# A change to a kernel

A Trainium2 kernel in raw Bass. Each change is traced through the code before it is run; then its result is given, and at the end why.

## The inputs

From the reference program:

~~~python
kernel_name = 'mk_adaln_ffn_d1_seqx_r2_ff45a4'
~~~

The reference program's inputs, by name, type and shape:

~~~text
x: float32 [32, 128, 2048]
cond_128: float32 [32, 128]
fside_S_0: float32 [128]
L0_cond_weight: float32 [128, 32, 9]
L0_cond_c_weight: float32 [128, 128]
L0_ffn_gate: float32 [8, 16]
L0_ffn_kernel: float32 [2048, 2048]
L0_ffn_bias: float32 [2048]
L0_ffn_lora_A: float32 [16, 32, 2048]
L0_ffn_lora_B: float32 [16, 2048, 32]
L0_ffn_lora_A_shared: float32 [32, 2048]
L0_ffn_lora_B_shared: float32 [2048, 32]
~~~

## The kernel

This version passes the check below. Parts that the changes do not touch are left out, as marked.

~~~python
from contextlib import ExitStack
import concourse.bass as bass
from concourse import mybir
F32 = mybir.dt.float32
F32R = mybir.dt.float32r
ALU = mybir.AluOpType
AX_X = mybir.AxisListType.X
P = 128
NS, CH, L = 32, 128, 2048
GR, TAPS = 4, 9
GC = CH // GR
S4 = 4
WIN = 16
HALF = L // 2
# ... lines 15 to 20 left out
NP = NS // 2
# ... lines 22 to 24 left out
QS = NP // 2
# ... lines 26 to 39 left out
ADD_E1, ADD_U2, ADD_L11, ADD_P5, ADD_P5B, ADD_U3_21, ADD_L21, ADD_U3B, ADD_L22, ADD_L12 = range(1, 11)
ADDS = (("E1", 0, 0, None), ("U2", 0, 1, None), (EV_L11, 0, 0, ADD_E1), (EV_P5, 0, 1, ADD_U2), (EV_P5, 1, 1, None),
        ("U3", 1, 0, None), (EV_L21, 1, 0, ADD_U3_21), ("U3", 1, 1, ADD_P5B), (EV_L22, 1, 1, ADD_U3B),
        (EV_L12, 0, 1, ADD_P5))
NADD = len(ADDS)
LAST_ADD = ((ADD_L11, 0, 0), (ADD_L21, 1, 0), (ADD_L22, 1, 1), (ADD_L12, 0, 1))
# ... lines 46 to 53 left out
def build(nc, x, cond, conv_bias, conv_w, c_weight, gate, W, ffn_bias, lora_A, lora_B, lora_As, lora_Bs, out):
# ... lines 55 to 65 left out
    T4_d, T5_d, T6_d, T7_d = (dram(n, (NCH, P, HALF)) for n in ("T4", "T5", "T6", "T7"))
    V4_d, V5_d, V6_d, V7_d = (dram(n, (NCH // 2, P, 512)) for n in ("V4", "V5", "V6", "V7"))
    Z4_d, Z5_d, Z6_d, Z7_d = (dram(n, (NCH // 2, P, 512)) for n in ("Z4", "Z5", "Z6", "Z7"))
    A11_d, A12_d, A22_d = (dram(n, (NP, P, HALF)) for n in ("A11", "A12", "A22"))
    A21_d, S1_d = (dram(n, (NP, P, HALF)) for n in ("A21", "S1"))
    E1_d, U2_d, U3_d, U4_d = (dram(n, (NP, P, HALF)) for n in ("E1", "U2", "U3", "U4"))
    with ExitStack() as ctx:
        def sb(name, shape, dt=F32):
            return ctx.enter_context(nc.sbuf_tensor(name, shape, dt))
        def sem(name):
            return ctx.enter_context(nc.semaphore(name))
        w_hi = sb("w_hi", [P, SLOTS, HALF], F32R)
        w_lo = sb("w_lo", [P, SLOTS, HALF], F32R)
        y_t = sb("y_t", [P, 2, NCH, 2, P], F32R)
        st = sb("st", [P, 4, HALF])
        g = sb("g", [P, 8, HALF])
# ... lines 82 to 86 left out
        b_raw = sb("b_raw", [P, HALF])
        b_hi = sb("b_hi", [P, HALF], F32R)
        b_two = sb("b_two", [P, HALF], F32R)
# ... lines 90 to 105 left out
        W_v = W.rearrange("(w t) (c m) -> c t w m", t=WIN, m=HALF)
# ... lines 107 to 117 left out
        other = [x_raw[:, b * HALF:(b + 1) * HALF] for b in range(2)]
# ... lines 119 to 131 left out
        conv_place = [(xh_flat[:, k * HALF:(k + 1) * HALF], xl_flat[:, k * HALF:(k + 1) * HALF]) for k in range(2)] + [
            (cw_flat[:, 0:HALF], cw_flat[:, HALF:2 * HALF])]
# ... lines 134 to 136 left out
        y_part = [cw_flat[:, 2 * HALF:3 * HALF].rearrange("p (c h o) -> p c h o", h=2, o=P)] + [
# ... lines 138 to 146 left out
        part_src = [{"a11": y[0][:, 0:512], "a12": y[0][:, 512:HALF], "a21": y[1][:, 0:512], "a22": y[1][:, 512:HALF],
                     "S1": s_one, "S3": s_one, "S2": s_two, "S4": s_two} for y in pass_y]
        def second(t, v4, v5, v6, v7):
            return [t[0:4][:, :, 0:512], t[4:8][:, :, 0:512], v4, v6, v5, v7, t[4:8][:, :, 512:HALF]]
# ... lines 151 to 153 left out
        pass_out = [[g[:, 6], g[:, 0]], [g[:, 7], g[:, 1]]]
        bias_rows = [x_raw[:, 0:HALF], g[:, 5]]
# ... lines 156 to 244 left out
        x0_lo = sem("x0_lo")
        xq_act = sem("xq_act")
        xq_dve = sem("xq_dve")
        x_hi_ready = sem("x_hi_ready")
        x_lo_ready = sem("x_lo_ready")
        cb_in = [sem("cb_in0"), sem("cb_in1")]
        conv_done = sem("conv_done")
        y_evac = sem("y_evac")
        y_added = sem("y_added")
        yc_out = [sem("yc_out0"), sem("yc_out1")]
        a1_in = [sem("a1_in0"), sem("a1_in1")]
        s1_ready = sem("s1_ready")
        s2_ready = sem("s2_ready")
        other_in = [sem("other_in0"), sem("other_in1")]
        diff_ready = sem("diff_ready")
        s_out = [sem("s_out0"), sem("s_out1")]
        y_in = [sem("y_in0"), sem("y_in1")]
        y_hi_ready = sem("y_hi_ready")
        y_lo_ready = sem("y_lo_ready")
        a_in = sem("a_in")
        as_hi_ready = sem("as_hi_ready")
        a_hi_ready = sem("a_hi_ready")
        a_lo_ready = sem("a_lo_ready")
        ax_done = sem("ax_done")
        ax_upper = sem("ax_upper")
        ax_both = sem("ax_both")
        ax_sum = sem("ax_sum")
        ax_ready = sem("ax_ready")
        ax_hi_ready = sem("ax_hi_ready")
        ax_lo_ready = sem("ax_lo_ready")
        part_out = sem("part_out")
        axp_in = sem("axp_in")
        axs_out = [sem("axs_out0"), sem("axs_out1")]
        ax1_out = sem("ax1_out")
        axj_in = [sem("axj_in0"), sem("axj_in1")]
        axd_ready = sem("axd_ready")
        axd_hi_ready = sem("axd_hi_ready")
        axd_lo_ready = sem("axd_lo_ready")
        axd_out = sem("axd_out")
        axs_in = [sem("axs_in0"), sem("axs_in1")]
        b_in = sem("b_in")
        bsh_in = sem("bsh_in")
        b_hi_ready = sem("b_hi_ready")
        b_lo_ready = sem("b_lo_ready")
        sums_ready = sem("sums_ready")
        pass_ev = sem("pass_ev")
        pass_res = [sem("pass_res0"), sem("pass_res1")]
        pass_copied = sem("pass_copied")
        pass_u = sem("pass_u")
        pass_added = sem("pass_added")
        main_done = sem("main_done")
        lora_done = sem("lora_done")
        evac_act = sem("evac_act")
        evac_dve = sem("evac_dve")
# ... lines 299 to 304 stand in the diff
        u4_out = [sem("u4_out0"), sem("u4_out1")]
        def x_split_wait(eng, v):
            if v == 0:
                eng.wait_ge(x0_lo, GR)
            else:
                eng.wait_ge(x_lo_ready, 2 * v)
        def back(u):
            return u if u < 4 * NP else u - NP
        def evac_no(u):
            return back(u) - NP
        def phase_of(r):
            return 4 if r < QS else 6
        def first_pair(r):
            return phase_of(r) * NP + 2 * (r % QS)
        def y_no(u):
            return u if u < 4 * NP else u + 3 * NP
        def part_no(r, e):
            return 4 * NP + 8 * r + e if r < QS else 9 * NP + 7 * (r - QS) + e
        def part_nos(r, what):
            return part_no(r, PARTS[phase_of(r)].index(what))
        def w_no(f, c):
            return {4: 4 * NCH, 5: 4 * NCH + 14, 6: 5 * NCH + 14}.get(f, NCH * f) + c
        def t_no(f, c):
            return {4: 4 * NCH, 5: 4 * NCH + 12, 6: 5 * NCH + 12}.get(f, NCH * f) + c
        def t_free(f, c):
            n = t_no(f, c)
            return n - 3 if n < 4 * NCH + 16 else n - 1
        def w_slot(f, c):
            return last_slot[c] if f == 5 else (NCH * f + c) % SLOTS
        def pair_stage(F, n):
            return st[:, t_no(F, n) % 4] if n < 12 else xres[n % 2]
        def xres_no(u):
            return u % NP // 2 + (NP // 2 + 2 if u // NP == 5 else 1)
        def has_conv(u):
            return u < NU and u // NP in (0, 2)
        def conv_index(u):
            return u % NP + (NP if u // NP == 2 else 0)
        def outer_apart(v):
            return v not in (0, 1, NP, NP + 1)
        def added_index(v):
            return v - 2 if v < NP else v - 4
        def conv_sample(v):
            return 2 * (v % NP) + v // NP
        def y_index(u):
            return u - NP if u // NP == 1 else u - 2 * NP
        def next_x(u):
            if u in (2 * NP - 3, 2 * NP - 2):
                return NP if u == 2 * NP - 3 else None
            return conv_index(u + 2) if has_conv(u + 2) else None
        def lora_index(u):
            return LORA_PHASES.index(u // NP) * NP + u % NP
        def ax_index(u):
            return AX_PHASES.index(u // NP) * NP + u % NP
        def final_index(u):
# ... lines 359 to 363 left out
        def in_lora(u):
            return 0 <= u < NU and u // NP in LORA_PHASES
        def in_ax(u):
            return 0 <= u < NU and u // NP in AX_PHASES
        def early(u):
            return 0 <= u < NU and u // NP in (0, 2, 3)
        block = ctx.enter_context(nc.Block())
        @block.sync
        def _(sp):
            def load_x(v):
                if v == 1:
                    sp.wait_ge(q0_act, GR)
                    sp.wait_ge(q0_dve, GR)
                else:
                    sp.wait_ge(xq_act, v - 1)
                    sp.wait_ge(xq_dve, v - 1)
                if v == NP:
                    sp.wait_ge(bias_ready, 1)
                sp.dma_start(x_raw[:], x[conv_sample(v)]).then_inc(x_in, 16)
            def load_ctx(v):
                if v >= 2:
                    sp.wait_ge(y_evac, 4 * (v - 1))
                n = conv_sample(v)
                sp.dma_start(ctx_bias[:, v % 2, :], ctx_d[n:n + 1, :].to_broadcast([P, CH])).then_inc(cb_in[v % 2], 16)
            def load_lora_A(k):
                if k == 1:
                    sp.wait_ge(as_done, 1)
                elif k >= 2:
                    sp.wait_ge(w_lo_ready, 2 + 2 * k)
                sp.dma_start(la_raw[k], lora_A[:, k * R8:(k + 1) * R8, :]).then_inc(la_in[k], 16)
            def load_lora_B(q):
                sp.dma_start(lora_B_raw.rearrange("p (n r) -> p n r", r=RANK),
                             lora_B.rearrange("n (q p) r -> q p n r", p=P)[q]).then_inc(lb_raw_in, 16)
            def load_t(f, c):
                n = t_no(f, c)
                if n >= 4:
                    sp.wait_ge(w_lo_ready, t_free(f, c))
                if f == 2 and c == 0:
                    sp.wait_ge(form_out, 64 * NCH)
                sp.dma_start(st[:, n % 4], T_SRC[f][c]).then_inc(t_in[n % 4], 16)
            def load_pair(F, n):
                i, j = divmod(n, 2)
                if n < 12:
                    sp.wait_ge(w_lo_ready, t_free(F, n))
                elif F == 4:
                    sp.wait_ge(s_out[0], 16 * NP)
                    sp.wait_ge(pre_added, NP)
                else:
                    sp.wait_ge(pre_added, 2 * NP + n - 13)
                sp.wait_ge(form_out, 64 * (NCH + (4 if F == 4 else 8)))
                sp.dma_start(pair_stage(F, n).rearrange("p (c m) -> p c m", m=512),
                             PAIR_SRC[F][i][2 * j:2 * j + 2].rearrange("c p m -> p c m")
                             ).then_inc(t_in[t_no(F, n) % 4] if n < 12 else xres_in[n % 2], 16)
            def load_pass_out(r, j):
# ... lines 418 to 425 stand in the diff
                    sp.wait_ge(s1_ready, NP)
                    sp.wait_ge(yc_out[0], 16 * NV)
                    sp.wait_ge(yc_out[1], 16 * NV)
                    sp.wait_ge(stage_out[1], stores - 16 + 16 * q)
# ... lines 430 to 435 stand in the diff
                q, u = r % QS, first_pair(r) + j
                if r == 1:
                    sp.wait_ge(diff_ready, NP)
                else:
                    sp.wait_ge(y_lo_ready, part_no(r - 1, 0))
                    sp.wait_ge(sums_ready, 4 * (r - 1))
                sp.wait_ge(y_in[j], 16 * (y_index(u) // 2))
                sp.dma_start(pass_y[q % 2][j], (A22_d if r < QS else A12_d)[u % NP]).then_inc(y_in[j], 16)
            def load_pass_ax(r, j):
                q, u = r - QS, first_pair(r)
                if q == 0:
                    sp.wait_ge(lora_done, 2 * NP - 1 + j)
                elif q == 1:
                    sp.wait_ge(ax_done, 4 * NP)
                else:
                    sp.wait_ge(pass_ev, EVS * (r - 2) + (EV_L12, EV_L22)[j])
                sp.wait_ge(axd_out, 16 * NP)
                sp.wait_ge(axs_in[j], 16 * ((u - 5 * NP) // 2))
                sp.dma_start(pass_ax[q % 2][j].bitcast(F32), axs_d[2 * q + j]).then_inc(axs_in[j], 16)
            def load_two_ax(q, j):
                p = 2 * q + j
                if q >= 1:
                    sp.wait_ge(ax_ready, 3 * NP + p - 1)
                    sp.wait_ge(axd_lo_ready, p - 1)
                elif j == 0:
                    sp.wait_ge(ax_ready, 3 * NP)
                else:
                    sp.wait_ge(y_evac, 4 * NV)
                sp.wait_ge(part_out, 16 * (NP + p + 1))
                sp.wait_ge(ax1_out, 16 * NP)
                sp.dma_start(axp_two[j], part_2[p]).then_inc(axj_in[j], 16)
                sp.dma_start(axd_two[j], ax_first[p]).then_inc(axj_in[j], 16)
            def store_two_ax(q, j):
                p = 2 * q + j
                sp.wait_ge(ax_lo_ready, NP + p + 1)
                sp.dma_start(axs_2[p], ax_words[:, j]).then_inc(axs_out[j], 16)
            def store_two_axd(q, j):
                p = 2 * q + j
# ... lines 474 to 484 stand in the diff
                if ax_index(u) >= 1:
                    sp.wait_ge(a_lo_ready, ax_index(u) // 2)
                if f in (0, 1) and b == 0:
                    sp.wait_ge(amix_out[f], 16 * 2)
                sp.dma_start(a_raw[:], mixed_A[1 if f in (1, 4) else 0][:, b].rearrange("p k n -> p (k n)")
                             ).then_inc(a_in, 16)
            def load_y(u):
                f, p, b = u // NP, u % NP, u % 2
                if f == 1:
                    sp.wait_ge(yc_out[1], 16 * (p + 1))
                    if p < 2:
                        sp.wait_ge(form_out, 64 * NCH)
                elif f == 3 and p < 2:
                    sp.wait_ge(s2_ready, NP - 1 + p)
                elif f == 4:
                    sp.wait_ge(yc_out[1], 16 * (NP + p + 1))
                elif f == 5:
                    sp.wait_ge(s_out[0], 16 * (p + 1))
                elif f == 6:
                    sp.wait_ge(s_out[1], 16 * NP)
                if f == 5 and p < 2:
                    sp.wait_ge(y_lo_ready, part_no(QS - 1, 0))
                    sp.wait_ge(sums_ready, 4 * (QS - 1))
                elif u - 2 >= NP and (f != 3 or p >= 2):
                    sp.wait_ge(y_lo_ready, y_no(u - 2) + 1)
                src = {1: A12_d, 3: A11_d, 4: A22_d, 5: S1_d, 6: A12_d}[f]
                sp.dma_start(y_in_buf[b], src[p]).then_inc(y_in[b], 16)
            def load_other(u):
                p, b = u % NP, u % 2
                sp.wait_ge(yc_out[0], 16 * (NP + p + 1))
                if p < 2:
                    sp.wait_ge(xq_act, NV - 1)
                    sp.wait_ge(xq_dve, NV - 1)
                else:
                    sp.wait_ge(diff_ready, p - 1)
                sp.dma_start(other[b], A21_d[p]).then_inc(other_in[b], 16)
            def load_stage(u):
                f, p, b = u // NP, u % NP, u % 2
                if f == 5 and p < 2:
                    sp.wait_ge(stage_out[0], 16 * 2 * NP + 32 * (QS - 1 + p))
                else:
                    sp.wait_ge(stage_out[b], 16 * (u // 2 + (NP // 2 if f == 5 else 0)))
                src = {1: E1_d, 2: E1_d, 3: U2_d, 5: U3_d}[f]
                sp.dma_start(stage[b], src[p]).then_inc(stage_in[b], 16)
            def load_xres(u):
                f, p, b = u // NP, u % NP, u % 2
                n = lora_index(u)
                if p >= 2:
                    sp.wait_ge(pre_added, n - 1)
                elif f == 1:
                    sp.wait_ge(form_out, 64 * NCH)
                else:
                    sp.wait_ge(w_lo_ready, w_no(4, 13) + 1)
                    if p == 1:
                        sp.wait_ge(bias_ready, 2)
                sample = 2 * p + (1 if f == 5 else 0)
                cols = slice(0, HALF) if f == 1 else slice(HALF, L)
                sp.dma_start(xres[b], x[sample][:, cols]).then_inc(xres_in[b], 16)
            def load_b(u):
                f, b = u // NP, u % NP // 2
                n = b_index(u)
                cols = slice(0, HALF) if f in (1, 4) else slice(HALF, L)
# ... lines 547 to 560 left out
            def load_bias(half):
# ... lines 562 to 566 left out
                row = ffn_bias.rearrange("(a m) -> a m", a=1)[:, half * HALF:(half + 1) * HALF]
                for rows in (R2, R2 + RANK):
                    sp.dma_start(bias_rows[half][rows:rows + 1], row).then_inc(bias_in, 16)
            def load_u2(u):
# ... lines 571 to 573 left out
                else:
                    sp.wait_ge(stage_out[1], 16 * 2 * NP + 32 * (QS - 1 + p))
# ... lines 576 to 584 left out
            def store_stage(u):
# ... lines 586 to 590 left out
                dst = {0: E1_d[p], 1: out[2 * p][:, 0:HALF], 2: U2_d[p], 3: U3_d[p], 5: out[2 * p + 1][:, HALF:L]}[f]
                sp.dma_start(dst, stage[b]).then_inc(stage_out[b], 16)
# ... lines 593 to 736 left out
            load_pass_out(0, 0)
            load_pair(4, 11)
            store_stage(4 * NP - 1)
            for r in range(QS):
                more = r + 1 < QS
                if r >= 1:
                    for n in range(1, 4):
                        store_pass(r - 1, n)
                if more:
                    load_a(first_pair(r + 1))
                    for j in range(2):
                        load_pass_y(r + 1, j)
                    load_b(first_pair(r + 1))
                else:
                    for j in range(2):
                        load_y(5 * NP + j)
                    load_b(5 * NP)
                if 2 <= r < 6:
                    load_t(5, r - 2)
                if r == 1:
                    load_bias(1)
                if more:
                    for j in range(2):
                        load_pass_out(r + 1, j)
                else:
                    load_t(5, 4)
                    load_t(5, 5)
                    load_xres(5 * NP)
                store_two_ax(r, 0)
                store_two_axd(r, 0)
                if more:
                    load_two_ax(r + 1, 0)
                else:
                    load_t(5, 6)
                    load_stage(5 * NP)
                    load_u2(5 * NP)
                store_two_ax(r, 1)
                store_pass(r, 0)
                if not more:
                    load_t(5, 7)
                store_two_axd(r, 1)
                if more:
                    load_two_ax(r + 1, 1)
            for n in range(1, 4):
                store_pass(QS - 1, n)
            for u in range(5 * NP, QU):
                step(u)
            load_b(QU)
            load_pair(6, 10)
            load_pass_ax(QS, 0)
            load_pass_out(QS, 1)
            load_pass_out(QS, 0)
            load_pair(6, 11)
            load_pass_ax(QS, 1)
# ... lines 791 to 799 stand in the diff
                    for j in range(2):
                        load_pass_ax(r + 1, j)
                if r == QS:
                    sp.wait_ge(evac_u, NP)
                    sp.dma_start(U4_d[NP - 1], u2_buf[1]).then_inc(u4_out[1], 16)
                    store_stage(QU - 1)
                if more:
# ... lines 807 to 818 stand in the diff
            V = nc.gpsimd
            V.memset(ident[:], 0.0).then_inc(id_ready, 1)
            pool.wait_ge(id_ready, 1)
            V.affine_select(out=ident[:], in_=ident[:], compare_op=ALU.not_equal, fill=1.0, base=0,
                            pattern=[[-1, P]], channel_multiplier=1).then_inc(id_ready, 1)
            for j in range(NCH):
                if j == 0:
                    pool.wait_ge(aturn_done, 2 * 4)
                    pool.wait_ge(amix_out[0], 16 * 2)
                else:
                    pool.wait_ge(form_out, 64 * j)
                for i, quarter in enumerate((B11, B12, B21, B22)):
                    V.dma_start(g[:, 2 + i], quarter[j]).then_inc(form_in, 16)
                for i, (buf, dst) in enumerate(((5, T7_d), (3, T5_d), (2, T6_d), (4, T4_d))):
                    pool.wait_ge(form_done, 4 * j + i + 1)
                    V.dma_start(dst[j], g[:, buf]).then_inc(form_out, 16)
            b11, b12, b21, b22 = (xq_flat[:, k * 512:(k + 1) * 512] for k in range(4))
            def combine(i, c, src, dst):
                n = NCH + 4 * i + c
                pool.wait_ge(form_out, 64 * n)
                V.dma_start(xq_flat[:, 0:HALF], src[c]).then_inc(form_in, 16)
                V.dma_start(xq_flat[:, HALF:2 * HALF], src[c + 4]).then_inc(form_in, 16)
                pool.wait_ge(form_in, 64 * NCH + 32 * (4 * i + c + 1))
                V.tensor_tensor(b22, b22, b12, ALU.subtract).then_inc(form_done, 1)
                V.tensor_tensor(b12, b12, b11, ALU.subtract).then_inc(form_done, 1)
                pool.wait_ge(form_done, 4 * n + 2)
                V.tensor_tensor(b11, b22, b11, ALU.add).then_inc(form_done, 1)
                pool.wait_ge(form_done, 4 * n + 3)
                V.tensor_tensor(b21, b21, b11, ALU.subtract).then_inc(form_done, 1)
                pool.wait_ge(form_done, 4 * n + 4)
                for buf, to in zip((b22, b12, b11, b21), dst):
                    V.dma_start(to[c], buf).then_inc(form_out, 16)
            pool.wait_ge(x_lo_ready, 2 * (NP - 1))
            pool.wait_ge(pre_added, 4)
            for c in range(NCH // 2):
                combine(0, c, T4_d, (Z7_d, Z5_d, Z6_d, Z4_d))
            pool.wait_ge(form_out, 64 * (NCH + 4))
            V.memset(x_q[:, :, :, 0:1], 0.0).then_inc(edge_zero, 1)
            V.memset(x_q[:, :, :, XW - 1:XW], 0.0).then_inc(edge_zero, 1)
            pool.wait_ge(y_lo_ready, 2 * NP)
            for p in range(NP):
                pool.wait_ge(s2_ready, p + 1)
                V.dma_start(A12_d[p], s2_buf, accum_op=ALU.add).then_inc(s_out[1], 16)
            pool.wait_ge(x_lo_ready, 2 * (NV - 1))
            pool.wait_ge(diff_ready, 4)
            for c in range(NCH // 2):
                combine(1, c, B22, (V7_d, V5_d, V6_d, V4_d))
            for r in range(2 * QS):
                for j in range(2):
                    u = first_pair(r) + j
                    sample, c0 = (2 * (u % NP) + 1, 0) if r < QS else (2 * (u % NP), HALF)
                    pool.wait_ge(stage_in[j], 16 * ((u - NP) // 2 + 1))
                    if r >= 1:
                        pool.wait_ge(pass_added, NADD * (r - 1) + (ADD_E1, ADD_P5B)[j])
                    V.dma_start(pass_out[r % 2][j], x[sample][:, c0:c0 + HALF], accum_op=ALU.add).then_inc(pass_res[j], 16)
        @block.scalar
        def _(act):
            A = nc.scalar
            def split_t(f, c):
                n = t_no(f, c)
                act.wait_ge(t_in[n % 4], 16 * (n // 4 + 1))
                if f == 5:
                    act.wait_ge(pass_ev, EVS * (QS - 1) + (EV_P1, EV_P1, EV_P2, EV_P6, EV_P6, EV_P5, EV_P5, EV_P7)[c])
                elif f >= 2 and c < 3:
                    act.wait_ge(main_done, NP * (f - 1))
                elif f >= 1 and c >= 3:
                    act.wait_ge(w_used, 5 * (f - 1) + c - 2)
                A.copy(w_hi[:, w_slot(f, c)], st[:, n % 4]).then_inc(w_hi_ready, 1)
            def split_pair(F, n):
                if n < 12:
                    act.wait_ge(t_in[t_no(F, n) % 4], 16 * (t_no(F, n) // 4 + 1))
                else:
                    act.wait_ge(xres_in[n % 2], 16 * (NP // 2 + 1 if F == 4 else NP + 2))
                if n < 6:
                    if F == 6:
                        act.wait_ge(pass_ev, EVS * QS)
                    elif n < 3:
                        act.wait_ge(main_done, 3 * NP)
                    else:
                        act.wait_ge(conv_done, 4 * NV)
                elif n < 13:
                    act.wait_ge(w_used, (5 * 3 if F == 4 else 5 * 3 + 7) + n - 5)
                else:
                    act.wait_ge(main_done, 4 * NP if F == 4 else 5 * NP)
                A.copy(pair_w[F][n][0], pair_stage(F, n)).then_inc(w_hi_ready, 1)
            def hi_part(r, e):
                F, q = phase_of(r), r % QS
                n, what = len(PARTS[F]) * q + e, PARTS[F][e]
                if n >= YS:
                    was_q, was_e = divmod(n - YS, len(PARTS[F]))
                    was = PARTS[F][was_e]
                    act.wait_ge(pass_ev, EVS * (r - q + was_q) + READ_BY[was])
                    if F == 4 and was[0] == "a":
                        act.wait_ge(ax_done, 3 * NP + 2 * was_q + int(was[1]))
                elif n == 0:
                    if F == 4:
                        act.wait_ge(conv_done, 4 * NV)
                    else:
                        act.wait_ge(pass_ev, EVS * QS)
                else:
                    last = 4 * NP - 1 if F == 4 else QU - 1
                    act.wait_ge(main_done, back(last) + (0 if n < 3 else 1))
                    if F == 4:
                        act.wait_ge(ax_done, ax_index(last) + (0 if n < 3 else 1))
                if what[0] == "a":
                    j = int(what[1]) - 1
                    act.wait_ge(y_in[j], 16 * (y_index(first_pair(r)) // 2 + 1))
                else:
# ... lines 927 to 932 stand in the diff
                    act.wait_ge(pass_added, NADD * (r - 1) + ADD_E1)
                    act.wait_ge(pass_u, 2 * r - 1)
                else:
                    act.wait_ge(form_out, 64 * (NCH + 8))
                A.copy(e1_buf, pass_bank[EV_P1]).then_inc(pass_copied, 1)
            def x_rearrange_one(gr, r):
                return A.copy(x_q[r * GC:(r + 1) * GC, gr, :, 1:1 + P],
                              x_raw[gr * GC:(gr + 1) * GC, r:L:S4].rearrange("p (w j) -> p j w", j=S4))
            def x_rearrange(v):
                act.wait_ge(x_in, 16 * (v + 1))
                x_split_wait(act, v - 1)
                if v == NP:
                    act.wait_ge(edge_zero, 4)
                for gr in range(2):
                    for r in range(S4):
                        ins = x_rearrange_one(gr, r)
                ins.then_inc(xq_act, 1)
            def x_split_half(i):
                A.copy(x_hi[:, 2 * i:2 * i + 2], x_q[:, 2 * i:2 * i + 2]).then_inc(x_hi_ready, 1)
            def x_split(v):
                act.wait_ge(xq_act, v)
                act.wait_ge(xq_dve, v)
                act.wait_ge(conv_done, 4 * v)
                for i in range(2):
                    x_split_half(i)
            def y_hi(u):
                f, b = u // NP, u % 2
                if f == 5 and u % NP < 2:
                    act.wait_ge(pass_ev, EVS * (QS - 1) + (EV_P7, EV_P3)[b])
                    act.wait_ge(ax_done, 4 * NP)
                elif u >= 2:
                    act.wait_ge(main_done, back(u - 2) + 1)
                    if in_ax(u - 2):
                        act.wait_ge(ax_done, ax_index(u - 2) + 1)
                if f == 0:
                    act.wait_ge(y_evac, 4 * (u + 1))
                    src = g[:, 0]
                elif f == 2:
                    act.wait_ge(s2_ready, u % NP + 1)
                    src = s2_buf
                elif f == 3:
                    act.wait_ge(diff_ready, u % NP + 1)
                    src = y_in_buf[b]
                else:
                    act.wait_ge(y_in[b], 16 * (y_index(u) // 2 + 1))
                    src = y_in_buf[b]
                A.copy(y_buf[b][:, :, 0, :], src.rearrange("p (k o) -> p k o", o=P)).then_inc(y_hi_ready, 1)
            def a_split(u):
                f, p = u // NP, u % NP
                a = ax_index(u)
                if a >= 1:
                    act.wait_ge(ax_done, a)
                if p == 0:
                    if f == 0:
# ... lines 987 to 990 left out
            def b_split(u):
# ... lines 992 to 996 left out
                elif f in (4, 6) and p == 0:
                    act.wait_ge(lora_done, NP if f == 4 else 2 * NP)
                elif f != 1:
# ... lines 1000 to 1033 left out
            def copy_mixed_A(n):
# ... lines 1035 to 1037 left out
                elif n == 1:
                    act.wait_ge(ctx_out, 16)
                elif n < 4:
# ... lines 1041 to 1052 left out
            def ax_hi(u):
# ... lines 1054 to 1060 left out
                elif u % NP < 2:
# ... lines 1062 to 1137 left out
            def step(u):
                f, p = u // NP, u % NP
                pu, pf = u - 1, (u - 1) // NP
                if pf == 0:
                    act.wait_ge(main_done, u)
                    if pu >= 2:
                        act.wait_ge(stage_out[pu % 2], 16 * (pu // 2))
# ... lines 1145 to 1194 left out
            hi_part(0, 0)
            split_pair(4, 6)
            hi_part(0, 1)
            split_pair(4, 7)
            a_split(4 * NP)
            hi_part(0, 2)
            split_pair(4, 8)
            split_pair(4, 9)
            for r in range(QS):
                u, first, last = first_pair(r), r == 0, r + 1 == QS
                b_split(u)
                if first:
                    hi_part(r, 3)
                hi_part(r, 4)
                pass_copy(r)
                if last:
                    for c in range(3):
                        split_t(5, c)
                copy_ax(ax_index(u))
                hi_part(r, 5)
                if first:
                    split_pair(4, 10)
                    split_pair(4, 11)
                ax_hi(u)
                axd_hi(u)
                hi_part(r, 6)
                if first:
                    split_pair(4, 12)
                copy_ax(ax_index(u + 1))
                if first:
                    ax_hi(u + 1)
                hi_part(r, 7)
                if first:
                    split_pair(4, 13)
                if not last:
                    hi_part(r + 1, 0)
                if not first:
                    ax_hi(u + 1)
                if not last:
                    a_split(u + 2)
                    for e in range(1, 3):
                        hi_part(r + 1, e)
                else:
                    for c in range(3, 6):
                        split_t(5, c)
                    y_hi(5 * NP)
                axd_hi(u + 1)
                if not last:
                    hi_part(r + 1, 3)
            for c in range(6, 8):
                split_t(5, c)
            for u in range(5 * NP, QU):
                step(u)
            hi_part(QS, 0)
            split_pair(6, 6)
            hi_part(QS, 1)
            split_pair(6, 7)
            hi_part(QS, 2)
            split_pair(6, 8)
            for r in range(QS, 2 * QS):
                first = r == QS
                if first:
                    hi_part(r, 3)
                    split_pair(6, 9)
                else:
                    b_split(first_pair(r))
# ... lines 1261 to 1266 stand in the diff
                hi_part(r, 5)
                if first:
                    split_pair(6, 11)
                    split_pair(6, 12)
                hi_part(r, 6)
# ... lines 1272 to 1279 stand in the diff
            def split_t(f, c):
                w = w_slot(f, c)
                dve.wait_ge(w_hi_ready, w_no(f, c) + 1)
                V.tensor_tensor(w_lo[:, w], st[:, t_no(f, c) % 4], w_hi[:, w].bitcast(F32), ALU.subtract
                                ).then_inc(w_lo_ready, 1)
            def split_pair(F, n):
                dve.wait_ge(w_hi_ready, w_no(F, n) + 1)
                hi, lo = pair_w[F][n]
                V.tensor_tensor(lo, pair_stage(F, n), hi.bitcast(F32), ALU.subtract).then_inc(w_lo_ready, 1)
            def lo_part(r, e):
                F, q = phase_of(r), r % QS
                n = len(PARTS[F]) * q + e
                dve.wait_ge(y_hi_ready, part_no(r, e) + 1)
                V.tensor_tensor(y_part[n % YS][:, :, 1, :], part_src[q % 2][PARTS[F][e]].rearrange("p (k o) -> p k o", o=P),
                                y_part[n % YS][:, :, 0, :].bitcast(F32), ALU.subtract).then_inc(y_lo_ready, 1)
            def quarters(r):
                y = pass_y[r % 2]
                return y[0][:, 0:512], y[0][:, 512:HALF], y[1][:, 0:512], y[1][:, 512:HALF]
            def pass_s1_s2(r):
                a11, a12, a21, a22 = quarters(r)
                for j in range(2):
                    dve.wait_ge(y_in[j], 16 * (y_index(first_pair(r)) // 2 + 1))
                if r == 0:
                    dve.wait_ge(form_out, 64 * (NCH + 8))
                elif r == QS:
                    dve.wait_ge(y_lo_ready, part_no(QS - 1, 8))
                else:
                    dve.wait_ge(y_lo_ready, part_no(r, 0))
                V.tensor_tensor(s_one, a21, a22, ALU.add).then_inc(sums_ready, 1)
                dve.wait_ge(sums_ready, 4 * r + 1)
                V.tensor_tensor(s_two, s_one, a11, ALU.subtract).then_inc(sums_ready, 1)
            def pass_s4(r):
                a11, a12, a21, a22 = quarters(r)
                dve.wait_ge(sums_ready, 4 * r + 2)
                dve.wait_ge(y_lo_ready, part_nos(r, "S2") + 1)
                V.tensor_tensor(s_two, a12, s_two, ALU.subtract).then_inc(sums_ready, 1)
            def pass_s3(r):
                a11, a12, a21, a22 = quarters(r)
                dve.wait_ge(y_lo_ready, part_nos(r, "S1") + 1)
                V.tensor_tensor(s_one, a11, a21, ALU.subtract).then_inc(sums_ready, 1)
            def pass_u2(r):
                dve.wait_ge(pass_ev, EVS * r + EV_P6)
                dve.wait_ge(pass_copied, r + 1)
                if r >= 1:
                    dve.wait_ge(pass_u, 2 * r)
                    dve.wait_ge(pass_added, NADD * (r - 1) + ADD_U2)
                V.tensor_tensor(u2_sum, pass_bank[EV_P6], e1_buf, ALU.add).then_inc(pass_u, 1)
            def pass_u3(r):
                dve.wait_ge(pass_ev, EVS * r + EV_P7)
                dve.wait_ge(pass_u, 2 * r + 1)
                if r >= 1:
                    dve.wait_ge(pass_added, NADD * (r - 1) + ADD_U3B)
                else:
                    dve.wait_ge(as_hi_ready, 4)
                    dve.wait_ge(a_lo_ready, 3 * NP // 2 + 1)
                V.tensor_tensor(u3_sum, pass_bank[EV_P7], u2_sum, ALU.add).then_inc(pass_u, 1)
            def pass_add(r, n):
                what, j, h, before = ADDS[n - 1]
                half = pass_out[r % 2][j][:, h * 512:(h + 1) * 512]
                if before is None:
                    dve.wait_ge(pass_res[j], 16 * (r + 1))
                else:
                    dve.wait_ge(pass_added, NADD * r + before)
# ... lines 1343 to 1345 left out
                elif what in ("U2", "U3"):
# ... lines 1347 to 1351 left out
                V.tensor_tensor(half, src, half, ALU.add).then_inc(pass_added, 1)
# ... lines 1353 to 1370 left out
            def y_group(v, i):
                gr = GROUPS[i]
                dve.wait_ge(conv_done, 4 * v + i + 1)
                V.tensor_tensor(y_conv[:, :, gr * GC:(gr + 1) * GC], cps[:, gr, :].rearrange("p (t o) -> p t o", o=GC),
                                ctx_bias[:, v % 2, gr * GC:(gr + 1) * GC].unsqueeze(1).to_broadcast([P, WIN, GC]),
                                ALU.add).then_inc(y_added if outer_apart(v) else y_evac, 1)
                if outer_apart(v):
                    ends = y_conv.rearrange("p (a t) o -> p a t o", t=4)[:, 0:4:3, :, gr * GC:(gr + 1) * GC]
                    apart = acc[:, (v + 1 + i // 2) % 2, i % 2, :].rearrange("p (a h t o) -> p a h t o", a=2, h=2, o=GC)
                    for part in range(2):
                        dve.wait_ge(y_added, 2 * GR * added_index(v) + 2 * i + part + 1)
                        V.tensor_tensor(ends, apart[:, :, part], ends, ALU.add).then_inc((y_added, y_evac)[part], 1)
# ... lines 1383 to 1398 left out
            def sums(u):
# ... lines 1400 to 1405 left out
                V.tensor_tensor(s1_buf, g[:, 1], g[:, 0], ALU.add).then_inc(s1_ready, 1)
# ... lines 1407 to 1419 left out
            def form(j, half):
# ... lines 1421 to 1424 left out
                else:
# ... lines 1426 to 1428 left out
                    V.tensor_tensor(g[:, 4], g[:, 4], g[:, 2], ALU.add).then_inc(form_done, 1)
# ... lines 1430 to 1454 left out
            def pre_add(u):
# ... lines 1456 to 1458 left out
                V.tensor_tensor(stage[b], stage[b], xres[b], ALU.add).then_inc(pre_added, 1)
            def evac(u):
# ... lines 1461 to 1469 left out
                V.tensor_tensor(stage[b], acc_flat[b], stage[b], ALU.add).then_inc(evac_dve, 1)
            def sum_ax(u):
# ... lines 1472 to 1474 left out
                V.tensor_tensor(ax_tmp[:], ax_ps[0 if f < 4 else 1 + p % 2], ax_tmp[:], ALU.add).then_inc(ax_both, 1)
# ... lines 1476 to 1484 left out
                if f == 0:
                    V.tensor_tensor(ax[:], ax_tmp[:, 0:P], ax_tmp[:, P:2 * P], ALU.add).then_inc(ax_ready, 1)
                else:
                    V.tensor_tensor(ax_tmp[:, 0:P], ax_tmp[:, 0:P], ax_tmp[:, P:2 * P], ALU.add).then_inc(ax_sum, 1)
# ... lines 1489 to 1493 left out
                    V.tensor_tensor(ax[:], ax_prev[:] if f < 4 else axp_two[p % 2], ax_tmp[:, 0:P], ALU.add
# ... lines 1495 to 1519 left out
            V.tensor_reduce(rep[:], ident[:].rearrange("p (a r) -> p r a", r=R8), AX_X, ALU.add).then_inc(rep_ready, 1)
# ... lines 1521 to 1536 left out
            def copy_turned_A(n):
                i, j = divmod(n, 4)
                h, c0 = j // 2, j % 2 * 4
# ... lines 1540 to 1542 left out
                V.tensor_copy(a_stage[h][:, :, c0 * R8:(c0 + 4) * R8].rearrange("p q (c r) -> p q c r", c=4),
                              cps[:, GROUPS[j], :].rearrange("p (c q r) -> p q c r", c=4, r=R8)).then_inc(aturn_copied, 1)
            def copy_mixed_B(q):
                dve.wait_ge(bmix_upper, q + 1)
                V.tensor_tensor(b_stage, cps[0:NB * R8, 1, :], b_stage, ALU.add).then_inc(bmix_copied, 1)
# ... lines 1548 to 1562 left out
            V.tensor_tensor(ctx_sum, acc[0:NS, 1, 0, 0:CH], bias_bc, ALU.add).then_inc(ctx_ready, 1)
# ... lines 1564 to 1603 left out
            V.tensor_copy(b_two[R2:P, :], ax_tmp[R2:P, 0:1].to_broadcast([R2, HALF])).then_inc(btwo_zero, 1)
# ... lines 1605 to 1628 left out
            def evac_u4(pu):
# ... lines 1630 to 1634 left out
                V.tensor_tensor(u2_buf[pu % 2], acc_flat[pu % 2], u2_buf[pu % 2], ALU.add).then_inc(evac_u, 1)
# ... lines 1636 to 1710 left out
            for r in range(QS):
# ... lines 1712 to 1719 left out
                if not first:
                    pass_add(r, ADD_E1)
# ... lines 1722 to 1748 left out
                if first:
                    pass_add(r, ADD_E1)
# ... lines 1751 to 1757 left out
                pass_add(r, ADD_P5B)
# ... lines 1759 to 1787 left out
            for r in range(QS, 2 * QS):
# ... lines 1789 to 1807 left out
                else:
                    pass_add(r, ADD_E1)
# ... lines 1810 to 1816 left out
                if first:
# ... lines 1818 to 1820 left out
                    pass_add(r, ADD_E1)
# ... lines 1822 to 1826 left out
                pass_add(r, ADD_P5B)
# ... lines 1828 to 1840 left out
        def _(pe):
# ... lines 1842 to 1851 left out
            def conv(v):
                for i, gr in enumerate(GROUPS):
# ... lines 1854 to 1857 left out
                    elif i == 0:
# ... lines 1859 to 1871 left out
                    elif v in (NP, NP + 1) and i == 0:
# ... lines 1873 to 1912 left out
            def ax_part(u):
# ... lines 1914 to 1919 left out
                elif u == 2 * NP - 1:
# ... lines 1921 to 1971 left out
            def product(u):
# ... lines 1973 to 1981 left out
                if u >= 2:
                    if u - 2 < NP:
                        pe.wait_ge(evac_act, u - 1)
                    elif u - 2 in STEPS:
                        pe.wait_ge(evac_dve, evac_no(u - 2) + 1)
                    else:
                        pe.wait_ge(pass_added, NADD * (QS - 1) + (ADD_L21, NADD)[b])
                        pe.wait_ge(pass_u, 2 * QS)
                for c in range(NCH):
# ... lines 1991 to 2003 left out
                    elif p == NP - 1 and c < (7 if f in (3, 5) else 5):
# ... lines 2005 to 2055 left out
            def pass_product(r, i, ev, joined=False):
                F, q = phase_of(r), r % QS
# ... lines 2058 to 2085 left out
            def pass_lora(r, j, h, ev, alone=False):
                F, q, u = phase_of(r), r % QS, first_pair(r) + j
# ... lines 2088 to 2099 left out
            def bank_out(r, n):
                if r >= 1:
                    pe.wait_ge(pass_added, NADD * (r - 1) + n)
# ... lines 2103 to 2105 left out
            def one_pass(r):
                F, first = phase_of(r), r % QS == 0
# ... lines 2108 to 2130 left out
                bank_out(r, ADD_P5B)
# ... lines 2132 to 2175 left out
~~~

## The check

Each version is built for the chip and then run in the instruction-level simulator with its race detector on. The run must end, and the outputs must be finite and agree with the reference within bounds. A version can fail by a data race, a semaphore race, a deadlock, NaN or inf, wrong values, a read of memory that it has not written, or a refusal by the build. The simulator fills memory that was never written with NaN and refuses most reads of bytes that still belong to an earlier tile.

## Change 1, to the kernel above

~~~diff
--- before.py
+++ after.py
@@ -299,6 +299,7 @@
         evac_u = sem("evac_u")
         stage_in = [sem("stage_in0"), sem("stage_in1")]
         stage_out = [sem("stage_out0"), sem("stage_out1")]
+        pass_stored = [[sem(f"pass_stored{q}{j}") for j in range(2)] for q in range(2)]
         xres_in = [sem("xres_in0"), sem("xres_in1")]
         pre_added = sem("pre_added")
         u2_in = [sem("u2_in0"), sem("u2_in1")]
@@ -418,8 +419,10 @@
                 F, q = phase_of(r), r % QS
                 p = 2 * q + j
                 stores = 16 * 2 * NP if F == 4 else 16 * 7 * NP // 2
-                if q >= 2:
+                if q >= 2 and F == 4:
                     sp.wait_ge(stage_out[j], stores + 32 * (q - 1))
+                elif q >= 2:
+                    sp.wait_ge(pass_stored[q % 2][j], 32 * (q // 2))
                 elif j == 0:
                     sp.wait_ge(stage_out[q], stores)
                 elif F == 4:
@@ -430,6 +433,8 @@
                 else:
                     sp.wait_ge(u4_out[q], 16 * (NP // 2))
                 if F == 6:
+                    if q >= 1:
+                        sp.wait_ge(pass_added, NADD * (r - 1) + (ADD_E1, ADD_P5B)[j])
                     sp.wait_ge(u4_out[p % 2], 16 * (p // 2 + 1))
                 sp.dma_start(pass_out[q % 2][j], (U3_d if F == 4 else U4_d)[p]).then_inc(stage_in[j], 16)
             def load_pass_y(r, j):
@@ -474,11 +479,11 @@
                 sp.wait_ge(axd_lo_ready, p + 1)
                 sp.dma_start(axs_d[p], axd_words).then_inc(axd_out, 16)
             def store_pass(r, n):
-                F, q = phase_of(r), r % QS
+                q = r % QS
                 add, j, h = LAST_ADD[n]
                 sp.wait_ge(pass_added, NADD * r + add)
-                c0 = h * 512 + (0 if F == 4 else HALF)
-                sp.dma_start(out[2 * (2 * q + j) + (1 if F == 4 else 0)][:, c0:c0 + 512],
+                c0 = h * 512
+                sp.dma_start(out[2 * (2 * q + j) + 1][:, c0:c0 + 512],
                              pass_out[q % 2][j][:, h * 512:(h + 1) * 512]).then_inc(stage_out[j], 16)
             def load_a(u):
                 f, b = u // NP, u % NP // 2
@@ -791,9 +796,6 @@
             load_pair(6, 13)
             for r in range(QS, 2 * QS):
                 more = r + 1 < 2 * QS
-                if r > QS:
-                    store_pass(r - 1, 2)
-                    store_pass(r - 1, 3)
                 if more:
                     for j in range(2):
                         load_pass_y(r + 1, j)
@@ -807,12 +809,10 @@
                     load_b(first_pair(r + 1))
                     for j in range(2):
                         load_pass_out(r + 1, j)
-                store_pass(r, 0)
-                store_pass(r, 1)
-            store_pass(2 * QS - 1, 2)
-            store_pass(2 * QS - 1, 3)
             for b in range(2):
-                sp.wait_ge(stage_out[b], 16 * 7 * NP // 2 + 32 * QS)
+                sp.wait_ge(stage_out[b], 16 * 7 * NP // 2)
+                for q in range(2):
+                    sp.wait_ge(pass_stored[q][b], 32 * ((QS - q + 1) // 2))
                 sp.wait_ge(u4_out[b], 16 * (NP // 2))
         @block.gpsimd
         def _(pool):
@@ -927,6 +927,13 @@
                     act.wait_ge(sums_ready, 4 * r + SUM_NO[what])
                 A.copy(y_part[n % YS][:, :, 0, :], part_src[q % 2][what].rearrange("p (k o) -> p k o", o=P)
                        ).then_inc(y_hi_ready, 1)
+            def store_pass(r, n):
+                q = r % QS
+                add, j, h = LAST_ADD[n]
+                act.wait_ge(pass_added, NADD * r + add)
+                c0 = h * 512 + HALF
+                act.dma_start(out[2 * (2 * q + j)][:, c0:c0 + 512],
+                              pass_out[q % 2][j][:, h * 512:(h + 1) * 512]).then_inc(pass_stored[q % 2][j], 16)
             def pass_copy(r):
                 act.wait_ge(pass_ev, EVS * r + EV_P1)
                 if r >= 1:
@@ -1261,6 +1268,9 @@
                 hi_part(r, 4)
                 if first:
                     b_split(first_pair(r))
+                else:
+                    store_pass(r - 1, 2)
+                    store_pass(r - 1, 3)
                 pass_copy(r)
                 if first:
                     split_pair(6, 10)
@@ -1272,8 +1282,14 @@
                 if first:
                     split_pair(6, 13)
                 if r + 1 < 2 * QS:
-                    for e in range(4):
+                    for e in range(3):
                         hi_part(r + 1, e)
+                store_pass(r, 0)
+                store_pass(r, 1)
+                if r + 1 < 2 * QS:
+                    hi_part(r + 1, 3)
+            store_pass(2 * QS - 1, 2)
+            store_pass(2 * QS - 1, 3)
         @block.vector
         def _(dve):
             V = nc.vector
~~~

### Trace

1. Hunks in the diff's order.
   - New `pass_stored[q][j]`: four semaphores.
   - `load_pass_out`: for F == 6 and q >= 2 the wait moves from `stage_out[j]` to `pass_stored[q % 2][j]`. For F == 6 and q >= 1 there is an extra wait on `pass_added`.
   - SP `store_pass`: reduced to the phase 4 addresses.
   - SP phase 6 loop: all `store_pass` calls removed, and the final waits changed.
   - Scalar: a new `store_pass` reading `pass_out` and writing `out`, incrementing `pass_stored`.
   - Scalar phase 6 loop: stores (r-1, 2) and (r-1, 3) sit before `pass_copy(r)` for r > QS. Stores (r, 0) and (r, 1) sit after `hi_part(r + 1, 2)`, and `hi_part(r + 1, 3)` follows them. The last two stores come after the loop.

2. Constants: NP = 16, QS = 8, NADD = 10, HALF = 1024. Phase 4 passes are r = 0..7 and phase 6 passes are r = 8..15. `LAST_ADD` gives (3, j0, h0), (7, j1, h0), (9, j1, h1), (10, j0, h1). Each pass therefore makes two stores per j, which is 32 on `pass_stored[q % 2][j]`.

3. Is the reload count right? The load for q = 2 waits `32 * (2 // 2)` = 32, the two stores of q = 0. q = 3 waits 32 on set 1. q = 4 waits 64, the stores of q = 0 and 2. q = 7 waits 96 on set 1, from q = 1, 3, 5. Each is exactly the full number of stores that read that buffer. For q = 4, set 0 holds only the four stores of q = 0 and 2, because the stores of q = 4 need adds on the data that this load brings. No partial mix can satisfy the wait. The write-after-read on g[6], g[0], g[7] and g[1] closes.

4. Final waits. `32 * ((QS - q + 1) // 2)` gives 9 // 2 = 4, so 128, for q = 0, and 8 // 2 = 4, so 128, for q = 1. Four passes of each parity give 4 * 32 = 128. `stage_out[b]` now ends at 16 * 56 = 896. Its contributions are the stage stores of phases 0, 1, 2, 3 and 5, 8 each, making 40, plus phase 4 passes, 8 * 2 = 16. The total is 56, so the wait is both reachable and complete.

5. The first loads of phase 6. For q = 0, j = 0 the wait is `stage_out[0]` at 896, and for q = 1, j = 0 it is `stage_out[1]` at 896. The last odd store is `store_stage(QU - 1)`, issued at r == QS before `load_pass_out(QS + 1, ...)`. No phase 6 store adds to `stage_out` any more, so 896 is the final value and cannot be met by something else.

6. Does removing the SP stores let `stage_in[j]` mix two loads? The Pool engine waits `stage_in[j]` at `16 * ((u - NP) // 2 + 1)`. The Trainium skill's DMA page warns that two DMAs in flight on one semaphore can fill a count together. The load for r + 1 now waits `pass_added` at 10r + 1 for j = 0 and 10r + 5 for j = 1. Add 1 is the first on j = 0 and add 5 the first on j = 1. Both have `before` None, so both wait `pass_res[j]` at 16(r + 1). That count comes from the Pool DMA issued after its `stage_in` wait for r. Load r + 1 is thus ordered after that wait, even for r + 1 = 9, where no old buffer wait applies.

7. Are the stored bytes final? For j = 0, h = 0 the adds are E1 (1) and L11 (3). For j = 0, h = 1 they are U2 (2), P5 (4) and L12 (10). For j = 1, h = 0 they are U3 (6) and L21 (7). For j = 1, h = 1 they are P5 (5), U3 (8) and L22 (9). The scalar store waits `NADD * r + add` with add 3, 7, 9 or 10, each the last on its half. The increments are attached to the adds. The accumulating Pool DMA precedes all of them through `pass_res`.

8. Addresses. The scalar store writes `out[2 * (2 * q + j)]` at columns 1024 + h * 512, the old phase 6 formula with F == 6. Phase 1 stored columns 0:HALF of the even samples, so there is no overlap. SP `store_pass` is called only with r < QS in the printed SP loops, giving odd samples at h * 512, as before. An fp32 SBUF to DRAM copy from ACT is plain HWDGE and legal, with 128 partitions.

9. Coverage of calls. Scalar r = 8: no old stores, then (8, 0) and (8, 1). r = 9: (8, 2), (8, 3), then (9, 0) and (9, 1). r = 15: (14, 2), (14, 3), (15, 0), (15, 1), and afterwards (15, 2), (15, 3). All 32 stores are made once.

10. Can SP now block on something that only SP would release? At iteration r it waits for adds 1 and 5 of pass r. Inputs of pass r (y, ax, b and its own `pass_out`) were issued in iteration r - 1 or before the loop. If vector work for r + 1 comes before those adds, its y and ax loads already precede this wait. For q >= 2 it also waits for stores of pass (r + 1) - 2 = r - 1. Those are issued by scalar in its iteration r, before `pass_copy(r)`, and SP owes them nothing later.

11. Can scalar block itself? Stores (r - 1, 2) and (r - 1, 3) wait for adds 9 and 10 of pass r - 1, before `pass_copy(r)` and `hi_part(r, 5)`. Adds are numbered cumulatively, so adds 9 and 10 of r - 1 come before add 1 of r. A cycle would need the vector queue to place `pass_u2(r)` or `lo_part(r, 5)` ahead of them, or the tensor queue to use such a part before EV_L12 of r - 1. The vector and tensor loop bodies are left out here, so no finding can be based on them.

12. Stores (r, 0) and (r, 1) wait for adds 3 and 7 of pass r, with parts 0 to 2 of r + 1 already issued and `hi_part(r + 1, 3)` held back. A cycle forms if `lo_part(r + 1, 3)` is ahead of add 7 of r in the vector queue. The order is left out. `b_split(first_pair(r + 1))` was already after these parts and keeps its place.

13. Other SP loads that lost the stores as a brake: `load_pass_y(r + 1)` waits `y_lo_ready` at `part_no(r, 0)`, `sums_ready` at 4r and its previous `y_in`. `load_pass_ax(r + 1)` waits `pass_ev` of pass r - 1 and the previous `axs_in`. Both guard their own buffers. `load_b` has its waits in lines left out.

14. Weighing. Counts, addresses, buffer reuse and the shared `stage_in` semaphore all close. The riskiest new access is the reload of `pass_out[q % 2][j]` against a scalar-issued store, closed by `sp.wait_ge(pass_stored[q % 2][j], 32 * (q // 2))`. The residual risk is a cycle through the unprinted vector order around the scalar waits, with no printed line that makes one. The forecast is a pass.

Verdict before the run: it passes the check (chance of passing: 80 in 100).

### Result

The version passed the check. It also gave the right result on a Trainium2 chip.

## Why change 1 passed

A near version failed with a semaphore race:

~~~text
SemaphoreRace: Activation (I-4678) increments semaphore 242:pass_stored0 from 32 to 48 and is not ordered after SP (I-2005)'s wait for it >= 32, which can be met by Activation (I-4641) (incremented it to 16), Activation (I-4657) (incremented it to 32) and also by Activation (I-4657) (incremented it to 32) and this update: on hardware the wait may pass after either.
~~~

From that version to this one:

~~~diff
--- before.py
+++ after.py
@@ -300,5 +300,5 @@
         stage_in = [sem("stage_in0"), sem("stage_in1")]
         stage_out = [sem("stage_out0"), sem("stage_out1")]
-        pass_stored = [sem("pass_stored0"), sem("pass_stored1")]
+        pass_stored = [[sem(f"pass_stored{q}{j}") for j in range(2)] for q in range(2)]
         xres_in = [sem("xres_in0"), sem("xres_in1")]
         pre_added = sem("pre_added")
@@ -423,5 +423,5 @@
                     sp.wait_ge(stage_out[j], stores + 32 * (q - 1))
                 elif q >= 2:
-                    sp.wait_ge(pass_stored[j], 32 * (q - 1))
+                    sp.wait_ge(pass_stored[q % 2][j], 32 * (q // 2))
                 elif j == 0:
                     sp.wait_ge(stage_out[q], stores)
@@ -812,5 +812,6 @@
             for b in range(2):
                 sp.wait_ge(stage_out[b], 16 * 7 * NP // 2)
-                sp.wait_ge(pass_stored[b], 32 * QS)
+                for q in range(2):
+                    sp.wait_ge(pass_stored[q][b], 32 * ((QS - q + 1) // 2))
                 sp.wait_ge(u4_out[b], 16 * (NP // 2))
         @block.gpsimd
@@ -933,5 +934,5 @@
                 c0 = h * 512 + HALF
                 act.dma_start(out[2 * (2 * q + j)][:, c0:c0 + 512],
-                              pass_out[q % 2][j][:, h * 512:(h + 1) * 512]).then_inc(pass_stored[j], 16)
+                              pass_out[q % 2][j][:, h * 512:(h + 1) * 512]).then_inc(pass_stored[q % 2][j], 16)
             def pass_copy(r):
                 act.wait_ge(pass_ev, EVS * r + EV_P1)
~~~

The likeliest place to break was the reload of `pass_out[q % 2][j]`: SP overwrites bytes that ScalarE-issued DMAs store. In the near version, all stores of one j counted on one semaphore, and SP waited `32 * (q - 1)`. At q = 2 that is 32, meant for the two j = 0 stores of r = 8. The first store of r = 9 uses the other buffer, does not depend on this reload and also increments `pass_stored[j]`. The message shows this: 4641 and 4657 reach 32, while 4678 (likely that r = 9 store) goes from 32 to 48 unordered with SP's wait. On hardware its increments could fill in for an unfinished r = 8 store.

Here `pass_stored[q % 2][j]` with `32 * (q // 2)` counts only stores from the reloaded buffer. The next increment on that semaphore belongs to the stores of q. They wait `pass_added`, whose adds need `pass_res`, hence the Pool accumulate, hence `stage_in` from this reload, hence SP's wait. The final waits are 128 for each set and j.

Rule: a wait must not be satisfiable by an increment that is ordered neither after it nor after the increments it counts. It comes from the message. The Trainium skill's DMA page gives the hardware ground: two DMAs in flight on one semaphore can fill a count together.

The trace in hindsight. Step 3 decided it: "No partial mix can satisfy the wait" is right.
Step 6, "no old buffer wait applies", is false: r + 1 = 9 waits `stage_out[1]` at 896 for j = 0 and `u4_out[1]` at 128 for j = 1.
Step 10, "Those are issued by scalar in its iteration r", is false for two of four: `store_pass(r, 0)` and `store_pass(r, 1)` run in their own iteration.
Step 13, "waits `pass_ev` of pass r - 1", is false at r + 1 = 9, which waits `ax_done` at 64.
Steps 11 and 12 rested on left-out vector and tensor order. The result settles those deadlock doubts.

To carry over. When stores from two alternating buffers move to another queue, check that each reload's wait counts every store of that buffer, and that the next increment on its semaphore is ordered after the wait, as by depending on the reload behind it, or after the increments that the wait counts.
